# A change to a kernel

A Trainium2 kernel in Tile. Each change is traced through the code before it is run; then its result is given, and at the end why.

## The inputs

From the reference program:

~~~python
kernel_name = 'mk_xattn_seq_d2_seqx_r4_39c4d2'
~~~

The reference program's inputs, by name, type and shape:

~~~text
x: float32 [16, 128, 512]
ctx_2048: float32 [16, 128, 512]
L0_xattn_ln1_w: float32 [512]
L0_xattn_ln1_b: float32 [512]
L0_xattn_ln2_w: float32 [512]
L0_xattn_ln2_b: float32 [512]
L0_xattn_maa_x: float32 [512]
L0_xattn_maa_w1: float32 [512, 160]
L0_xattn_maa_w2: float32 [5, 32, 512]
L0_xattn_maa_stack: float32 [1, 5, 512]
L0_xattn_time_decay: float32 [512]
L0_xattn_td_w1: float32 [512, 64]
L0_xattn_td_w2: float32 [64, 512]
L0_xattn_u: float32 [32, 16, 1]
L0_xattn_Wr: float32 [512, 512]
L0_xattn_Wk: float32 [512, 512]
L0_xattn_Wv: float32 [512, 512]
L0_xattn_Wg: float32 [512, 512]
L0_xattn_Wo: float32 [512, 512]
L0_xattn_gn_w: float32 [512]
L0_xattn_gn_b: float32 [512]
L0_xattn_ffn_maa_k: float32 [512]
L0_xattn_ffn_maa_r: float32 [512]
L0_xattn_Wfk: float32 [512, 512]
L0_xattn_Wfr: float32 [512, 512]
L0_xattn_Wfv: float32 [512, 512]
L1_xattn_Wn: float32 [128, 128]
L1_xattn_bn: float32 [128]
L1_xattn_Wm: float32 [128, 128]
L1_xattn_bm: float32 [128]
L1_xattn_Wl: float32 [128, 128]
L1_xattn_bl: float32 [128]
L1_xattn_Wo: float32 [128, 128]
L1_xattn_bo: float32 [128]
~~~

## The kernel

This version passes the check below.

~~~python
from contextlib import ExitStack, nullcontext
import concourse.bass as bass
import concourse.tile as tile
from concourse import mybir
from concourse._compat import with_exitstack
FP = mybir.dt.float32
FPR = mybir.dt.float32r
I32 = mybir.dt.int32
AF = mybir.ActivationFunctionType
ALU = mybir.AluOpType
AX = mybir.AxisListType
B, L, E, H, S = 16, 128, 512, 32, 16
EPS = 1e-5
(V_LN1W, V_LN1B, V_MAAX, V_TD, V_U, V_GNW, V_GNB, V_LN2W, V_LN2B, V_FMK, V_FMR) = range(11)
NV = 11
n = 2
G = B // n
NT = n * L
PRO = (1, 2, 4, 8, 16)
LEV = (4, 8, 16)
WOFF = {2: 0, 4: 64, 8: 96, 16: 112, 32: 120}
OFF = [0, 1, 2, 3, 4, 4]
ORDER = [3, 4, 2, 1, 0, 5]
DLY = [-0.2, 0.2, 0.0, 0.4, 0.8, 0.4]
EARLY = {0: [0, 1], 1: [2, 3], 2: [4, 5, 6, 7]}
LASTX = 2
@with_exitstack
def rwkv_xattn_kernel(ctx: ExitStack, tc: tile.TileContext, a: dict, out: bass.AP):
    nc = tc.nc
    const = ctx.enter_context(tc.tile_pool(name="const", bufs=1))
    small = ctx.enter_context(tc.tile_pool(name="small", bufs=4))
    ps = ctx.enter_context(tc.tile_pool(name="ps", bufs=1, space=bass.MemoryType.PSUM))
    dr = ctx.enter_context(tc.tile_pool(name="dr", bufs=2, space=bass.MemoryType.DRAM))
    sb = ctx.enter_context(tc.tile_pool(name="sb", bufs=2))
    sb1 = ctx.enter_context(tc.tile_pool(name="sb1", bufs=1))
    xpool = ctx.enter_context(tc.tile_pool(name="xp", bufs=2))
    PSB = dict(bx=2, c=2, pt=1, lv=1, ls=1, la=1)
    def T(tag, g=None, last=None):
        if g == G - 1 and last:
            tag = last
        return dict(tag=tag, bufs=PSB[tag])
    def load(name, shape, dt=FP):
        t = const.tile(shape, dt, name=name)
        nc.sync.dma_start(out=t, in_=a[name])
        return t
    def loadx(g):
        x = xpool.tile([128, n, 512], FP, name="x")
        nc.sync.dma_start(out=x, in_=a["x"][n * g : n * g + n].rearrange("b t e -> t b e"))
        return [x[:, b] for b in range(n)]
    def loadxn(g):
        t = [sb.tile([128, 512], FP, name="xn") for _ in range(n)]
        for b in range(n):
            nc.sync.dma_start(out=t[b], in_=a["x"][n * g + b])
        return t
    x0 = loadxn(0)
    vec = load("vec", [128, NV, 4])
    ident = load("ident", [128, 128])
    st = load("st", [128, 2, 4, B])
    w1 = load("maa_w1", [128, 4, 160])
    LATE = dict(td_w1=[128, 4, 64], td_w2=[128, 512], l1w=[128, 4, 128], l1b=[128, 4], emat=[128, 32], bdm=[128, 8, 16],
                lvm=[128, 3, 16], dgm=[128, 32])
    late = {k: const.tile(v, I32 if k in ("lvm", "dgm") else FP, name=k) for k, v in LATE.items()}
    td1, td2, l1w, l1b, emat, bdm, lvm, dgm = late.values()
    WnT, WmT, Wl, WoT = (l1w[:, i, :] for i in range(4))
    wcT = const.tile([128, 128], FP, name="wcT")
    cb = const.tile([128, 1], FP, name="cb")
    def load_late():
        for k in late:
            nc.sync.dma_start(out=late[k], in_=a[k])
        nc.vector.tensor_scalar(vec[:, V_GNW : V_GNB + 1, :], vec[:, V_GNW : V_GNB + 1, :], 0.5, None, ALU.mult)
        pc = ps.tile([128, 512], FP, name="pc", **T("ls"))
        nc.tensor.matmul(pc[:, 0:128], lhsT=Wl, rhs=WoT, start=True, stop=True)
        nc.tensor.matmul(pc[:, 128:129], lhsT=WoT, rhs=l1b[:, 2:3], start=True, stop=True)
        nc.vector.tensor_copy(wcT, pc[:, 0:128])
        nc.vector.tensor_tensor(cb, pc[:, 128:129], l1b[:, 3:4], ALU.add)
    mhalf = const.tile([128, 1], FP, name="mhalf")
    nc.gpsimd.memset(mhalf, -0.5)
    halft = const.tile([128, 1], FP, name="halft")
    nc.gpsimd.memset(halft, 0.5)
    stk = [const.tile([98, 5, 256], FPR, name=f"sk{i}") for i in range(2)]
    KX = const.tile([128, 4 * n, 8, 64], FP, name="KX")
    VX = const.tile([128, 4, 4, 128], FP, name="VX")
    AM = const.tile([128, n, 32, 32], FP, name="AM")
    PP = const.tile([128, 4, 516], FP, name="PP")
    def clear():
        for sk in stk:
            nc.gpsimd.memset(sk[96:98].bitcast(FP), 1.0)
        nc.gpsimd.memset(PP.rearrange("p a f -> p (a f)"), 0.0)
        nc.gpsimd.memset(KX.rearrange("p a h s -> p (a h s)"), 0.0)
        nc.gpsimd.memset(VX.rearrange("p c q f -> p (c q f)"), 0.0)
        nc.gpsimd.memset(AM.rearrange("p b h s -> p (b h s)"), 0.0)
    D = {}
    def rownorm(dst, xap, tag, how, ssum=None):
        sm = lambda nm, w=1: small.tile([128, w], FP, name=nm, tag=tag + nm)
        rs, nb = sm("rs"), sm("nb")
        lin = lambda o, i, scale, bias: nc.vector.tensor_scalar(o, i, scale, bias, ALU.mult, ALU.add)
        if how == "dve":
            st6, mv = sm("st6", 6), sm("mv", 2)
            nc.vector.bn_stats(st6, xap)
            nc.vector.bn_aggr(mv, st6)
            lin(nb, mv[:, 0:1], -1.0, 0.0)
            lin(rs, mv[:, 1:2], 1.0, EPS)
        else:
            if ssum is None:
                ssum = sm("su")
                nc.scalar.activation(dst, xap, AF.Identity, accum_out=ssum)
            lin(nb, ssum, -1.0 / E, 0.0)
            sq = sm("sq")
            nc.scalar.activation(dst, xap, AF.Square, bias=nb, accum_out=sq)
            lin(rs, sq, 1.0 / E, EPS)
        D["pow"] = nc.gpsimd.tensor_tensor(rs, rs, mhalf[:, 0:1], ALU.pow).ins
        nc.vector.tensor_tensor(nb, nb, rs, ALU.mult)
        nc.scalar.activation(dst, xap, AF.Identity, bias=nb, scale=rs)
    def axpb(dst, x, vi, y):
        for cc in range(4):
            nc.vector.scalar_tensor_tensor(dst[:, cc], x[:, cc], vec[:, vi, cc : cc + 1], y[:, cc], ALU.mult, ALU.add)
    w2s = const.tile([98, 5, 512], FPR, name="w2s")
    def stack_w2():
        a2 = a["maa_w2"].rearrange("p f e -> p (f e)")
        ws = w2s.rearrange("p f e -> p (f e)")
        for i in range(3):
            c = slice(1024 * i, min(1024 * i + 1024, 2560))
            w2 = sb.tile([128, 1024], FP, name="w2", tag="wb")[:, 0 : c.stop - c.start]
            for r in range(3):
                nc.sync.dma_start(out=w2[32 * r : 32 * r + 32], in_=a2[:, c])
            nc.vector.tensor_copy(ws[0:96, c], w2[0:96])
            nc.vector.tensor_tensor(ws[32:64, c], w2[32:64], ws[32:64, c].bitcast(FP), ALU.subtract)
        ms = sb.tile([128, 1024], FP, name="ms", tag="wb")[0:5]
        nc.sync.dma_start(out=ms[:, 0:512], in_=a["maa_stack"].rearrange("p f e -> (p f) e"))
        msh = sb.tile([128, 512], FPR, name="msh", tag="wb")[0:5]
        nc.vector.tensor_copy(msh, ms[:, 0:512])
        msl = sb.tile([128, 512], FPR, name="msl", tag="wc")[0:5]
        nc.vector.tensor_tensor(msl, ms[:, 0:512], msh.bitcast(FP), ALU.subtract)
        msD = dr.tile([2, 5, 512], FP, name="msD", bufs=1)
        nc.sync.dma_start(out=msD[0], in_=msh.bitcast(FP))
        nc.sync.dma_start(out=msD[1], in_=msl.bitcast(FP))
        nc.sync.dma_start(out=w2s[96:98].bitcast(FP), in_=msD)
    wvc = dr.tile([2, 128, 2, 512], FP, name="wvc", bufs=1)
    def center_wv():
        for m2 in range(2):
            wvs = sb.tile([128, 2, 512], FP, name="wvs", tag="wb")
            nc.sync.dma_start(out=wvs, in_=a["Wv"][m2])
            wv = wvs.rearrange("p m (h j) -> p (m h) j", j=16)
            mj = small.tile([128, 64], FP, name="mj", bufs=1)
            nc.vector.tensor_reduce(mj, wv, AX.X, ALU.add)
            nc.vector.tensor_scalar(mj, mj, 1.0 / S, None, ALU.mult)
            nc.vector.tensor_tensor(wv, wv, mj[:, :, None].to_broadcast([128, 64, 16]), ALU.subtract)
            nc.sync.dma_start(out=wvc[m2], in_=wvs)
    JORD = [0, 3, 1, 2, 4]
    def norm_T(xs, sidx, vw, vb, g, xT, how, ssum):
        xn = []
        for b in range(n):
            t = xs[b] if how == "dve" else sb.tile([128, 512], FP, name="xn")
            rownorm(t, xs[b], "ln", how, ssum[b])
            xn.append(t)
        nc.gpsimd.tensor_copy(xT[:, :, :, 0], st[:, sidx, :, n * g : n * g + n])
        for c0 in range(0, 4, 2):
            pt = ps.tile([128, 2, n, 128], FP, name="pt", **T("pt"))
            for c in range(2):
                for b in range(n):
                    nc.tensor.transpose(pt[:, c, b], xn[b][:, 128 * (c0 + c) : 128 * (c0 + c) + 128], ident)
            for c in range(2):
                cc = c0 + c
                nc.scalar.activation(xT[:, cc, :, 1:129], pt[:, c], AF.Identity,
                                     bias=vec[:, vb, cc : cc + 1], scale=vec[:, vw, cc : cc + 1])
    def wpair(nm, m2):
        late = nm in ("Wo", "Wfk", "Wfr", "Wfv")
        t = sb.tile([128, 2, 512], FP, name="wb", tag="wc" if late else "wb", bufs=2)
        nc.sync.dma_start(out=t, in_=wvc[m2] if nm == "Wv" else a[nm][m2])
        return t
    def proj(nm, xm, m2):
        pj = ps.tile([128, 2, NT], FP, name="pj", **T("bx"))
        wb = wpair(nm, m2).rearrange("p m (c f) -> p m c f", c=4)
        for m in range(2):
            for cc in range(4):
                nc.tensor.matmul(pj[:, m], lhsT=wb[:, m, cc, :], rhs=xm[:, cc], start=cc == 0, stop=cc == 3)
        return pj.rearrange("p c (b t) -> p c b t", b=n)
    def stageB(g):
        D.setdefault(g, {})
        yield
        x = x0 if g == 0 else loadxn(g)
        xaT = sb.tile([128, 4, n, 129], FP, name="xaT")
        norm_T(x, 1, V_LN1W, V_LN1B, g, xaT, "dve", (None, None))
        yield
        sx = sb.tile([128, 4, n, 128], FP, name="sx")
        nc.vector.tensor_tensor(sx, xaT[:, :, :, 0:128], xaT[:, :, :, 1:129], ALU.subtract)
        xq = sb1.tile([128, 4, n, 128], FP, name="xq", tag="gt")
        axpb(xq, sx, V_MAAX, xaT[:, :, :, 1:129])
        if g == 0:
            with tc.issue_after(D["pow"]):
                clear()
            stack_w2()
            load_late()
        p1 = ps.tile([128, 2, NT], FP, name="p1", **T("bx"))
        for k, f in enumerate((128, 32)):
            for cc in range(4):
                nc.tensor.matmul(p1[0:f, k], lhsT=w1[:, cc, 128 * k : 128 * k + f], rhs=xq[:, cc], start=cc == 0,
                                 stop=cc == 3)
        hl = sb1.tile([128, 2, 2, NT], FPR, name="thhl", tag="gt")
        th = sb.tile([128, 2, NT], FP, name="th", tag="xn")
        for k, f in enumerate((128, 32)):
            nc.scalar.activation(th[0:f, k], p1[0:f, k], AF.Tanh)
            nc.scalar.copy(hl[0:f, 0, k], th[0:f, k])
            nc.vector.tensor_tensor(hl[0:f, 1, k], th[0:f, k], hl[0:f, 0, k].bitcast(FP), ALU.subtract)
        sk = stk[g % 2]
        for i, f in enumerate(JORD):
            src = slice(32 * (f % 4), 32 * (f % 4) + 32)
            nc.vector.tensor_copy(sk[0:32, f], hl[src, 0, f // 4])
            nc.scalar.copy(sk[32:64, f], hl[src, 0, f // 4])
            (nc.vector.tensor_copy if i % 2 else nc.scalar.copy)(sk[64:96, f], hl[src, 1, f // 4])
        D[g].update(xaT=xaT, sx=sx)
        if g == 0:
            center_wv()
        yield
    def stageB2(g):
        d = D[g]
        xaT, sx, sk = d["xaT"], d["sx"], stk[g % 2]
        mixed = {}
        def mix(j):
            t = mixed.pop(j) if j in mixed else mix_(j)
            i = JORD.index(j)
            if i < 4:
                mixed[JORD[i + 1]] = mix_(JORD[i + 1])
            return t
        def mix_(j):
            xm = sb.tile([128, 4, n, 128], FP, name="xm", tag="xm")
            for c2 in range(2):
                px = ps.tile([128, 2, NT], FP, name="px", **T("bx"))
                for c in range(2):
                    cc = 2 * c2 + c
                    nc.tensor.matmul(px[:, c], lhsT=w2s[:, j, 128 * cc : 128 * cc + 128], rhs=sk[:, j],
                                     start=True, stop=True)
                sl = slice(2 * c2, 2 * c2 + 2)
                nc.vector.tensor_tensor(xm[:, sl], px.rearrange("p c (b t) -> p c b t", b=n), sx[:, sl], ALU.mult)
                nc.vector.tensor_tensor(xm[:, sl], xm[:, sl], xaT[:, sl, :, 1:129], ALU.add)
            return xm
        def do_w():
            xm = mix(1)
            pd = ps.tile([128, L], FP, name="pd", **T("bx"))
            for cc in range(4):
                for b in range(n):
                    nc.tensor.matmul(pd[64 * b : 64 * b + 64], lhsT=td1[:, cc, :], rhs=xm[:, cc, b], start=cc == 0,
                                     stop=cc == 3)
            dt = sb1.tile([128, L], FP, name="dt")
            nc.scalar.activation(dt, pd, AF.Tanh)
            w = sb1.tile([128, 4, n, 128], FP, name="w")
            pw = [ps.tile([128, 4, L], FP, name="pw", **T("bx")) for _ in range(n)]
            for m in range(4):
                for b in range(n):
                    f = slice(64 * b, 64 * b + 64)
                    nc.tensor.matmul(pw[b][:, m], lhsT=td2[f, 128 * m : 128 * m + 128], rhs=dt[f], start=True, stop=True)
            for m in range(4):
                for b in range(n):
                    nc.scalar.activation(w[:, m, b], pw[b][:, m], AF.Exp, bias=vec[:, V_TD, m : m + 1])
            nc.scalar.activation(w, w, AF.Exp, scale=-1.0)
            d["w"] = w
        def chan(nm, j, name):
            xm = mix(j)
            t = sb.tile([128, 4, n, 128], FP, name=name)
            for m2 in range(2):
                nc.scalar.copy(t[:, 2 * m2 : 2 * m2 + 2], proj(nm, xm, m2))
            d[name] = t
        def do_v():
            xm = mix(2)
            wbs = [wpair("Wv", m2) for m2 in range(2)]
            vt = sb.tile([128, n, 512], FP, name="vt")
            for b in range(n):
                pv = ps.tile([128, 512], FP, name="pv", **T("bx"))
                for m in range(4):
                    nc.tensor.matmul(pv, lhsT=xm[:, m, b], rhs=wbs[m // 2][:, m % 2], start=m == 0, stop=m == 3)
                nc.scalar.copy(vt[:, b], pv)
            d["vt"] = vt
            vD = d["vD"] = dr.tile([128, n, 512], FP, name="vD")
            nc.sync.dma_start(out=vD, in_=vt)
        def do_g():
            xm = mix(4)
            gt = sb1.tile([128, 4, n, 128], FP, name="gt", tag="gt")
            for m2 in range(2):
                pj4 = proj("Wg", xm, m2)
                sl = slice(2 * m2, 2 * m2 + 2)
                nc.scalar.activation(gt[:, sl], pj4, AF.Tanh, scale=0.5)
                nc.vector.scalar_tensor_tensor(gt[:, sl], gt[:, sl], 1.0, pj4, ALU.add, ALU.mult)
            gD = dr.tile([128, 4, n, 128], FP, name="gD", bufs=4)
            d["last"] = nc.sync.dma_start(out=gD, in_=gt)
            d["gD"] = gD
        for j in JORD:
            (lambda: chan("Wk", 0, "k"), do_w, do_v, lambda: chan("Wr", 3, "r"), do_g)[j]()
            yield
    def stageR(g):
        d = D[g]
        k, r, w, vt = d["k"], d["r"], d["w"], d["vt"]
        wl = sb1.tile([128, 4 * n, 124], FP, name="wl")
        src = w.rearrange("p c b t -> p (c b) t")
        for m in PRO:
            v = src.rearrange("p a (k s) -> p a k s", s=2)
            dst = wl[:, :, WOFF[2 * m] : WOFF[2 * m] + 64 // m]
            nc.vector.tensor_tensor(dst, v[:, :, :, 0], v[:, :, :, 1], ALU.mult)
            src = dst
        kf, rf = (t.rearrange("p c b t -> p (c b) t") for t in (k, r))
        s0 = sb1.tile([128, n, 4, 16], FP, name="s0")
        nc.sync.dma_start(out=s0.rearrange("p b c j -> p (b c j)"), in_=a["s0"][g])
        sm = small.tile([128, n, 4], FP, name="sm")
        nc.vector.tensor_reduce(sm, s0, AX.X, ALU.add)
        nc.vector.tensor_scalar(sm, sm, 1.0 / S, None, ALU.mult)
        nc.vector.tensor_tensor(s0, s0, sm[:, :, :, None].to_broadcast([128, n, 4, 16]), ALU.subtract)
        dg = PP.rearrange("p a (s q) -> p a s q", s=4)
        four = lambda t, b, o, k: t[:, :, b].rearrange("p a (q s) -> p a s q", s=4)[:, :, o : o + k]
        ru = sb1.tile([128, 4, n, 128], FP, name="ru", tag="at")
        for cc in range(4):
            nc.scalar.activation(ru[:, cc], r[:, cc], AF.Identity, scale=vec[:, V_U, cc : cc + 1])
        def pairs(b):
            tt = lambda o, x, y: nc.vector.tensor_tensor(o, x, y, ALU.mult)
            tt(dg[:, :, :, 0:128:4], four(ru, b, 0, 4), four(k, b, 0, 4))
            tt(dg[:, :, 0:3, 1:129:4], four(r, b, 1, 3), four(k, b, 0, 3))
            kw = sb1.tile([128, 4, 2, 32], FP, name="kw")
            tt(kw, four(k, b, 0, 2), four(w, b, 1, 2))
            tt(dg[:, :, 0:2, 2:129:4], four(r, b, 2, 2), kw)
            tt(kw[:, :, 0], kw[:, :, 0], w[:, :, b, 2:128:4])
            tt(dg[:, :, 0, 3:129:4], r[:, :, b, 3:128:4], kw[:, :, 0])
            pq = ps.tile([128, 512], FP, name="pq", **T("lv"))
            for cc in range(4):
                nc.tensor.matmul(pq[32 * cc : 32 * cc + 32], lhsT=emat, rhs=PP[:, cc, 0:512], start=True, stop=True)
            pc = sb1.tile([128, 512], FP, name="pc4", tag="kt")
            nc.scalar.copy(pc, pq)
            p4 = ps.tile([128, 4, 4, 32], FP, name="p4", **T("pt"))
            for q in range(4):
                nc.tensor.transpose(p4[:, q].rearrange("p c h -> p (c h)"), pc[:, 128 * q : 128 * q + 128], ident)
            for cc in range(4):
                nc.vector.copy_predicated(
                    AM[:, b, 8 * cc : 8 * cc + 8].rearrange("p h (q s) -> p h q s", s=4),
                    dgm.rearrange("p (q s) -> p q s", s=4)[:, None].to_broadcast([128, 8, 8, 4]),
                    p4[:, :, cc, 0:8].rearrange("p s h -> p h s")[:, :, None].to_broadcast([128, 8, 8, 4]))
        def expand(li):
            m = LEV[li]
            ks = sb1.tile([128, 4 * n, 64], FP, name="ks", tag="sq")
            nc.scalar.copy(ks.rearrange("p a (q m) -> p a q m", m=m),
                           kf.rearrange("p a (q s m) -> p a q s m", s=2, m=m)[:, :, :, 0])
            for h in range(8):
                p = slice(16 * h, 16 * h + 16)
                nc.sync.dma_start(out=KX[p, :, h], in_=ks[p])
        def wblock(m, half):
            if m == 1:
                return w.rearrange("p c b (q s) -> p (c b) q s", s=2)[:, :, :, half : half + 1]
            v = wl[:, :, WOFF[m] : WOFF[m] + 128 // m].rearrange("p a (q s) -> p a q s", s=2)[:, :, :, half : half + 1]
            return v if m == 1 else v.to_broadcast([128, 4 * n, 64 // m, m])
        def decay(t, m, half):
            v = t.rearrange("p a (q s m) -> p a q s m", s=2, m=m)[:, :, :, half]
            nc.vector.tensor_tensor(v, v, wblock(m, 1 - half), ALU.mult)
        for b in range(n):
            pairs(b)
            yield
        decay(kf, 1, 0)
        decay(kf, 2, 0)
        expand(0)
        decay(kf, 4, 0)
        decay(rf, 1, 1)
        decay(rf, 2, 1)
        yield
        for li, m in enumerate(LEV):
            pl = []
            for b in range(n):
                t = ps.tile([128, 512], FP, name="pl", **T("lv"))
                for cc in range(4):
                    for c in range(4):
                        cs = slice(32 * c, 32 * c + 32)
                        nc.tensor.matmul(t[cs, 128 * cc : 128 * cc + 128], lhsT=r[:, cc, b, cs],
                                         rhs=KX[:, n * cc + b, :, 16 * c : 16 * c + 16], start=True, stop=True)
                nc.vector.copy_predicated(
                    AM[:, b].rearrange("p h (q s m) -> p h q s m", s=2, m=m)[:, :, :, 0],
                    lvm[:, li].rearrange("p (q m) -> p q m", m=m)[:, None].to_broadcast([128, 32, 16 // m, m]),
                    t.rearrange("p (h q m) -> p h q m", h=32, m=m))
                yield
            decay(rf, m, 1)
            if li < 2:
                expand(li + 1)
                decay(kf, 2 * m, 0)
            yield
        y = sb1.tile([128, n, 512], FP, name="y")
        var = small.tile([128, n, 32], FP, name="var", bufs=2)
        for b in range(n):
            for q in range(4):
                nc.sync.dma_start(out=VX[32 * q : 32 * q + 32, :, q],
                                  in_=d["vD"][:, b, 128 * q : 128 * q + 128].rearrange("(c s) f -> s c f", s=32))
            pk = ps.tile([128, 512], FP, name="pk", **T("pt"))
            for cc in range(4):
                nc.tensor.transpose(pk[:, 128 * cc : 128 * cc + 128], k[:, cc, b], ident)
            kt = sb1.tile([128, 512], FP, name="kt")
            nc.scalar.copy(kt, pk)
            Sx = sb1.tile([128, 4, 4, 8, 16], FP, name="Sx")
            Sc = s0[:, b, :, None, :].to_broadcast([128, 4, 4, 16])
            def spread(c, src):
                o = Sx[:, c].rearrange("p m (a q) j -> p m a (q j)", a=2)
                nc.vector.tensor_tensor(o, src, bdm.rearrange("p (a q) j -> p a (q j)", a=2)[:, None].to_broadcast([128, 4, 2, 64]), ALU.mult)
            nc.vector.tensor_tensor(Sx[:, 0], s0[:, b, :, None, :].to_broadcast([128, 4, 8, 16]),
                                    bdm[:, None].to_broadcast([128, 4, 8, 16]), ALU.mult)
            vb = vt[:, b].rearrange("p (q x j) -> p x q j", q=4, x=8)
            yield
            for c in range(3):
                cs = slice(32 * c, 32 * c + 32)
                pu = ps.tile([128, 4, 4, 16], FP, name="pu", **T("lv"))
                for cc in range(4):
                    for hf in range(2):
                        f = slice(64 * hf, 64 * hf + 64)
                        nc.tensor.matmul(pu[f, cc], lhsT=kt[cs, 128 * cc + 64 * hf : 128 * cc + 64 * hf + 64],
                                         rhs=vb[cs, 2 * cc + hf], start=True, stop=True)
                wc = wl.rearrange("p (c b) s -> p c b s", b=n)[:, :, b, WOFF[32] + c]
                Sn = sb.tile([128, 4, 4, 16], FP, name="Sn")
                nc.vector.tensor_tensor(Sn, Sc, wc[:, :, None, None].to_broadcast([128, 4, 4, 16]), ALU.mult)
                nc.vector.tensor_tensor(Sn, Sn, pu, ALU.add)
                spread(c + 1, Sn.rearrange("p m q j -> p m (q j)")[:, :, None].to_broadcast([128, 4, 2, 64]))
                Sc = Sn
                yield
            at = sb1.tile([128, 8, 128], FP, name="at")
            for x4 in range(2):
                pa = ps.tile([128, 4, 128], FP, name="pa", **T("pt"))
                for x in range(4):
                    nc.tensor.transpose(pa[:, x], AM[:, b, 4 * (4 * x4 + x) : 4 * (4 * x4 + x) + 4].rearrange("p h s -> p (h s)"), ident)
                nc.scalar.copy(at[:, 4 * x4 : 4 * x4 + 4], pa)
            yield
            po = ps.tile([128, 512], FP, name="po", **T("lv"))
            for cc in range(4):
                for c in range(4):
                    cs = slice(32 * c, 32 * c + 32)
                    nc.tensor.matmul(po[cs, 128 * cc : 128 * cc + 128], lhsT=r[:, cc, b, cs],
                                     rhs=Sx[:, c, cc].rearrange("p h j -> p (h j)"), start=True, stop=True)
                for x in (2 * cc, 2 * cc + 1):
                    for c in range(4):
                        cs = slice(32 * c, 32 * c + 32)
                        nc.tensor.matmul(po[cs, 64 * x : 64 * x + 64], lhsT=at[:, x, cs],
                                         rhs=VX[:, c, :, 16 * x : 16 * x + 16], start=False, stop=True,
                                         skip_group_check=True)
            yield
            nc.scalar.copy(y[:, b], po)
            sq = sb1.tile([128, 512], FP, name="sq")
            nc.scalar.activation(sq, y[:, b], AF.Square)
            nc.vector.tensor_reduce(var[:, b], sq.rearrange("p (h j) -> p h j", j=16), AX.X, ALU.add)
            yield
        v, t, rs = (small.tile([128, n, 32], FP, name=q, bufs=2) for q in ("gv", "gt", "gr"))
        nc.vector.tensor_scalar(v, var, 1.0 / S, EPS, ALU.mult, ALU.add)
        nc.vector.tensor_scalar(t.bitcast(I32), v.bitcast(I32), 1, None, ALU.logical_shift_right)
        nc.vector.tensor_scalar(rs.bitcast(I32), t.bitcast(I32), -1, 0x5F3759DF, ALU.mult, ALU.add)
        for _ in range(4):
            nc.vector.tensor_tensor(t, rs, rs, ALU.mult)
            nc.vector.scalar_tensor_tensor(t, t, -0.5, v, ALU.mult, ALU.mult)
            nc.vector.scalar_tensor_tensor(rs, t, 1.5, rs, ALU.add, ALU.mult)
        y4 = y.rearrange("p b (h j) -> p (b h) j", j=16)
        nc.vector.tensor_tensor(y4, y4, rs.rearrange("p b h -> p (b h)")[:, :, None].to_broadcast([128, n * 32, 16]), ALU.mult)
        d["y"] = y
        yield
    def behind(g):
        return tc.issue_after(D[g]["last"].ins) if g < G else nullcontext()
    def stageC(g):
        d = D[g]
        with behind(g + 1):
            x = d["x"] = loadx(g)
            wo = [wpair("Wo", m2) for m2 in range(2)]
        d["ssum"] = [None, None]
        yT = sb1.tile([128, 4, n, 128], FP, name="yT")
        gt = sb1.tile([128, 4, n, 128], FP, name="gt2", tag="xk2")
        nc.sync.dma_start(out=gt, in_=d["gD"])
        for b in range(n):
            pt = ps.tile([128, 4, 128], FP, name="py", **T("pt"))
            for m in range(4):
                nc.tensor.transpose(pt[:, m], d["y"][:, b, 128 * m : 128 * m + 128], ident)
            for m in range(4):
                nc.scalar.activation(yT[:, m, b], pt[:, m], AF.Identity, bias=vec[:, V_GNB, m : m + 1],
                                     scale=vec[:, V_GNW, m : m + 1])
        nc.vector.tensor_tensor(yT, yT, gt, ALU.mult)
        xcT = sb1.tile([128, 4, n, 129], FP, name="xcT")
        sx2 = sb1.tile([128, 4, n, 128], FP, name="sx2")
        xk2 = sb1.tile([128, 4, n, 128], FP, name="xk2")
        def tokmajor(wname, act, use, wbs=None):
            wbs = wbs or [wpair(wname, m2) for m2 in range(2)]
            for b in range(n):
                pt = ps.tile([128, 512], FP, name="ptk", **T("c"))
                for m in range(4):
                    nc.tensor.matmul(pt, lhsT=act[:, m, b], rhs=wbs[m // 2][:, m % 2], start=m == 0, stop=m == 3)
                use(b, pt)
        def add(b, y, nm):
            su = small.tile([128, 1], FP, name=nm)
            nc.vector.scalar_tensor_tensor(x[b], y, 1.0, x[b], ALU.mult, ALU.add, accum_out=su)
            return su
        ssum = [None, None]
        def use_o(b, p):
            ssum[b] = add(b, p, "su2")
        tokmajor("Wo", yT, use_o, wo)
        yield
        norm_T(x, 0, V_LN2W, V_LN2B, g, xcT, "act", ssum)
        xc = xcT[:, :, :, 1:129]
        nc.vector.tensor_tensor(sx2, xcT[:, :, :, 0:128], xc, ALU.subtract)
        axpb(xk2, sx2, V_FMK, xc)
        axpb(sx2, sx2, V_FMR, xc)
        yield
        kk = sb1.tile([128, 4, n, 128], FP, name="kk", tag="yT")
        for m2 in range(2):
            pj = ps.tile([128, 2, NT], FP, name="pj", **T("c"))
            wb = wpair("Wfk", m2).rearrange("p m (c f) -> p m c f", c=4)
            for m in range(2):
                for cc in range(4):
                    nc.tensor.matmul(pj[:, m], lhsT=wb[:, m, cc, :], rhs=xk2[:, cc], start=cc == 0, stop=cc == 3)
            q = kk[:, 2 * m2 : 2 * m2 + 2]
            nc.scalar.activation(q, pj.rearrange("p c (b t) -> p c b t", b=n), AF.Relu)
            nc.scalar.activation(q, q, AF.Square)
        yield
        def use_r(b, p):
            t = sx2[:, :, b]
            nc.scalar.activation(t, p.rearrange("p (c t) -> p c t", c=4), AF.Tanh, scale=0.5)
            nc.scalar.activation(t, t, AF.Identity, scale=0.5, bias=halft)
        tokmajor("Wfr", sx2, use_r)
        yield
        def use_f(b, p):
            r = sx2[:, :, b]
            nc.vector.tensor_tensor(r, r, p.rearrange("p (c t) -> p c t", c=4), ALU.mult)
            xv = x[b].rearrange("p (c t) -> p c t", c=4)
            su = small.tile([128, 1], FP, name="su3")
            nc.vector.scalar_tensor_tensor(xv, r, 1.0, xv, ALU.mult, ALU.add, accum_out=su)
            d["ssum"][b] = su
        tokmajor("Wfv", kk, use_f)
        yield
    def inorm(xap, tag, how, ssum=None, tile_=dict(tag="l1n", bufs=1)):
        xn = sb.tile([128, 512], FP, name="l1n", **tile_)
        rownorm(xn, xap, tag, how, ssum)
        return xn
    def context(g, b):
        i = b % 2
        xs = sb1.tile([128, 512], FP, name="xs", tag=("yT", "xk2")[i])
        nc.sync.dma_start(out=xs, in_=a["ctx"][n * g + b])
        xsn = inorm(xs, "xs", "dve", None, dict(tag="e", bufs=2))
        mv = sb1.tile([128, 1024], FP, name="MVe", tag=("xcT", "sx2")[i])
        pm = ps.tile([128, 512], FP, name="pm", **T("ls"))
        nc.tensor.matmul(pm, lhsT=WmT, rhs=xsn, start=True, stop=True)
        nc.scalar.activation(mv[:, 0:512], pm, AF.Identity, bias=l1b[:, 1:2])
        pV = ps.tile([128, 512], FP, name="pV", **T("la"))
        for sc in range(4):
            sl = slice(128 * sc, 128 * sc + 128)
            nc.tensor.matmul(pV[:, sl], lhsT=xs[:, sl], rhs=wcT, start=True, stop=True)
        nc.scalar.copy(mv[:, 512:1024], pV)
        mvD = dr.tile([128, 1024], FP, name="mvD", bufs=16)
        nc.sync.dma_start(out=mvD, in_=mv)
        D.setdefault(g, {}).setdefault("mvD", []).append(mvD)
    def stageE(gs):
        for g in gs:
            for b in range(n):
                context(g, b)
                yield
    def stageX(g):
        d = D[g]
        d["MV"] = []
        for b in range(n):
            if g == G - 1:
                mv = sb.tile([128, 1024], FP, name="MVl", tag="xm")
            else:
                mv = sb.tile([128, 1024], FP, name="MV")
            with behind(g + 2):
                nc.sync.dma_start(out=mv, in_=d["mvD"][b])
            d["MV"].append(mv)
            yield
    def stageLb(g, b):
        d = D[g]
        xb = d["x"][b]
        mv = d["MV"][b]
        Mm, Vc = mv[:, 0:512], mv[:, 512:1024].rearrange("p (c t) -> p c t", c=4)
        xh = inorm(xb, "xh", "act", d["ssum"][b])
        pn = ps.tile([128, 512], FP, name="pn", **T("ls", g, ("pt", "bx")[b]))
        nc.tensor.matmul(pn, lhsT=WnT, rhs=xh, start=True, stop=True)
        Mn = sb.tile([128, 512], FP, name="Mn")
        nc.scalar.activation(Mn, pn, AF.Identity, bias=l1b[:, 0:1])
        for tt in range(4):
            tsl = slice(128 * tt, 128 * tt + 128)
            pS = ps.tile([128, 512], FP, name="pS", **T("ls", g, ("c", "lv")[b]))
            nc.tensor.matmul(pS, lhsT=Mn[:, tsl], rhs=Mm, start=True, stop=True)
            nm = small.tile([128, 3], FP, name="nm")
            nc.vector.tensor_reduce(nm[:, 0:1], pS, AX.X, ALU.max, negate=True)
            e = sb.tile([128, 512], FP, name="e")
            nc.scalar.activation(e, pS, AF.Exp, bias=nm[:, 0:1], accum_out=nm[:, 1:2])
            nc.vector.reciprocal(nm[:, 2:3], nm[:, 1:2])
            nc.scalar.activation(e, e, AF.Identity, scale=nm[:, 2:3])
            pA = ps.tile([128, 4, 128], FP, name="pA", **T("la", g, ("ls", "la")[b]))
            for sc in range(4):
                nc.tensor.transpose(pA[:, sc], e[:, 128 * sc : 128 * sc + 128], ident)
            AT = sb1.tile([128, 4, 128], FP, name="AT")
            nc.scalar.copy(AT, pA)
            pO = ps.tile([128, 128], FP, name="pO", **T("la", g, ("pt", "bx")[b]))
            for sc in range(4):
                nc.tensor.matmul(pO, lhsT=Vc[:, sc], rhs=AT[:, sc], start=sc == 0, stop=sc == 3)
            nc.vector.scalar_tensor_tensor(xb[:, tsl], pO, cb, xb[:, tsl], ALU.add, ALU.add)
            yield
        nc.sync.dma_start(out=out[n * g + b], in_=xb)
        yield
    def stageL(g):
        gens = [stageLb(g, b) for b in range(n)]
        while gens:
            for q in list(gens):
                try:
                    next(q)
                except StopIteration:
                    gens.remove(q)
            yield
    def interleave(streams):
        live = [[0, cnt, gen, dl, key] for gen, cnt, dl, key in streams]
        while live:
            live.sort(key=lambda s: s[3] + s[0] / s[1])
            s = next(s for s in live if all((q, s[4][1]) in done for q in NEED[s[4][0]]))
            try:
                next(s[2])
                s[0] += 1
            except StopIteration:
                live.remove(s)
                done.add(s[4])
    ST = [(stageB, 3), (stageB2, 5), (stageR, 30), (stageC, 5), (stageL, 6), (stageX, 2)]
    NEED = [(), (0,), (1,), (2,), (3, 5), (), ()]
    done = set()
    def step_of(k, g):
        if k == 5 and g == G - 1:
            return g + LASTX
        return g + OFF[k]
    for step in range(G + max(OFF)):
        streams = []
        for k in ORDER:
            for g in range(G):
                if step_of(k, g) == step:
                    streams.append((ST[k][0](g), ST[k][1], DLY[k], (k, g)))
        if step in EARLY:
            gs = EARLY[step]
            streams.append((stageE(gs), 2 * len(gs), 1, (6, step)))
        interleave(streams)
def _prep(np, inp):
    f = lambda nm: np.asarray(inp[nm])
    def rows(w):
        return w.reshape(4, 128, -1).transpose(1, 0, 2)
    def pairs(w):
        return w.reshape(2, 2, 128, 512).transpose(0, 2, 1, 3)
    def blocks(w):
        return pairs(w.reshape(4, 128, 4, 128).transpose(2, 1, 0, 3).reshape(4, 128, 512))
    L0 = lambda nm: f("L0_xattn_" + nm)
    L1 = lambda nm: f("L1_xattn_" + nm)
    r = {}
    r["x"] = f("x")
    ctx = f("ctx_2048")
    r["ctx"] = ctx
    for nm in ("Wk", "Wr", "Wg", "Wfk"):
        r[nm] = blocks(L0(nm).T)
    r["Wv"] = pairs(L0("Wv").T.reshape(512, 8, 4, 16).transpose(0, 2, 1, 3).reshape(512, 512))
    for nm in ("Wo", "Wfr", "Wfv"):
        r[nm] = pairs(L0(nm).T)
    r["maa_w1"] = rows(L0("maa_w1"))
    r["td_w1"] = rows(L0("td_w1"))
    r["td_w2"] = np.concatenate([L0("td_w2")] * 2)
    r["maa_w2"] = L0("maa_w2").transpose(1, 0, 2)
    r["maa_stack"] = L0("maa_stack").reshape(1, 5, 512)
    vs = [L0("ln1_w"), L0("ln1_b"), L0("maa_x"), L0("time_decay"), L0("u").reshape(512), L0("gn_w"),
          L0("gn_b"), L0("ln2_w"), L0("ln2_b"), L0("ffn_maa_k"), L0("ffn_maa_r")]
    r["vec"] = np.stack(vs).reshape(NV, 4, 128).transpose(2, 0, 1)
    r["st"] = ctx[:, 0:2].reshape(B, 2, 4, 128).transpose(3, 1, 2, 0)
    s0 = ctx[:, 2:18].reshape(G, n, 4, 8, 16, 16)
    r["s0"] = s0.transpose(0, 3, 4, 1, 2, 5).reshape(G, 128, n * 64)
    r["l1w"] = np.stack([L1("Wn").T, L1("Wm").T, L1("Wl"), L1("Wo").T], axis=1)
    r["l1b"] = np.stack([L1("bn"), L1("bm"), L1("bl"), L1("bo")], axis=1)
    r["ident"] = np.eye(128, dtype=np.float32)
    p = np.arange(128)
    r["emat"] = (p[:, None] // 16 == np.arange(32)).astype(np.float32)
    r["bdm"] = np.repeat(r["emat"][:, 0:8, None], 16, 2)
    t = p % 32
    q = np.arange(16)
    lv = []
    for m in LEV:
        s = q // m * 2 * m + q % m
        lv.append((t[:, None] // (2 * m) == s // (2 * m)) & (t[:, None] % (2 * m) >= m))
    r["lvm"] = np.stack(lv, 1).astype(np.int32)
    r["dgm"] = (t[:, None] // 4 == np.arange(32) // 4).astype(np.int32)
    return {k: np.ascontiguousarray(v) for k, v in r.items()}
def kernel(**inputs):
    import numpy as _np
    import concourse.bacc as _bacc
    import concourse.tile as _tile
    from concourse import mybir as _mybir
    from concourse.bass_utils import run_bass_kernel_spmd as _run
    nc = _bacc.Bacc("TRN2", target_bir_lowering=False, num_devices=1, dynamic_dma_scratch_size=1024)
    arrays, args = {}, {}
    for name, v in _prep(_np, inputs).items():
        arrays[f"in_{name}_dram"] = v
        args[name] = nc.dram_tensor(f"in_{name}_dram", v.shape, _mybir.dt.from_np(v.dtype), kind="ExternalInput").ap()
    o = nc.dram_tensor("out_0_dram", (B, L, E), FP, kind="ExternalOutput").ap()
    with _tile.TileContext(nc, schedule_with_timeline_sim=True) as tc:
        rwkv_xattn_kernel(tc, args, o)
    r = _run(nc, [arrays], core_ids=[0])
    return r.results[0]["out_0_dram"]
~~~

## The check

Each version is built for the chip and then run in the instruction-level simulator with its race detector on. The run must end, and the outputs must be finite and agree with the reference within bounds. A version can fail by a data race, a semaphore race, a deadlock, NaN or inf, wrong values, a read of memory that it has not written, or a refusal by the build. The simulator fills memory that was never written with NaN and refuses most reads of bytes that still belong to an earlier tile. Tile gives a tile its slot at its first write; tiles of one tag take their slots in the order in which the code first writes them, while other ready work may be reordered; a deadlock over slots is found when the kernel is built. The race detector takes semaphore waits and drains, with what follows from them, as order. Queue order serves between TensorE's matmuls and transposes, except in the row-tile case below; on another engine it does not order a compute instruction's write after an earlier compute instruction's read, whatever the distance. It also counts as data races, when nothing orders them, two engines on one PSUM bank and 32-partition quadrant, reads included; two matmuls from different row tiles of one tiling mode into one bank and quadrant; and two Pool instructions in which different Q7 cores both read or both write the same 16 partitions, the cores being counted from each operand's start partition. A wait on an engine's compute instruction covers its earlier compute instructions. Most reads of SBUF or PSUM bytes last written under another tensor's name are refused, padding included.

## Change 1, to the kernel above

~~~diff
--- before.py
+++ after.py
@@ -34,7 +34,7 @@
     sb = ctx.enter_context(tc.tile_pool(name="sb", bufs=2))
     sb1 = ctx.enter_context(tc.tile_pool(name="sb1", bufs=1))
     xpool = ctx.enter_context(tc.tile_pool(name="xp", bufs=2))
-    PSB = dict(bx=2, c=2, pt=1, lv=1, ls=1, la=1)
+    PSB = dict(bx=2, c=2, lv=2, ls=1, la=1)
     def T(tag, g=None, last=None):
         if g == G - 1 and last:
             tag = last
@@ -155,7 +155,7 @@
             xn.append(t)
         nc.gpsimd.tensor_copy(xT[:, :, :, 0], st[:, sidx, :, n * g : n * g + n])
         for c0 in range(0, 4, 2):
-            pt = ps.tile([128, 2, n, 128], FP, name="pt", **T("pt"))
+            pt = ps.tile([128, 2, n, 128], FP, name="pt", **T("c"))
             for c in range(2):
                 for b in range(n):
                     nc.tensor.transpose(pt[:, c, b], xn[b][:, 128 * (c0 + c) : 128 * (c0 + c) + 128], ident)
@@ -191,23 +191,27 @@
                 clear()
             stack_w2()
             load_late()
-        p1 = ps.tile([128, 2, NT], FP, name="p1", **T("bx"))
-        for k, f in enumerate((128, 32)):
-            for cc in range(4):
-                nc.tensor.matmul(p1[0:f, k], lhsT=w1[:, cc, 128 * k : 128 * k + f], rhs=xq[:, cc], start=cc == 0,
-                                 stop=cc == 3)
+        p1 = ps.tile([128, 2, NT], FP, name="p1", **T("c"))
+        for cc in range(4):
+            nc.tensor.matmul(p1[:, 0], lhsT=w1[:, cc, 0:128], rhs=xq[:, cc], start=cc == 0, stop=cc == 3)
+        for cc in range(4):
+            for q in range(4):
+                nc.tensor.matmul(p1[32 * q : 32 * q + 32, 1, 0:64], lhsT=w1[:, cc, 128:160],
+                                 rhs=xq[:, cc, q // 2, 64 * (q % 2) : 64 * (q % 2) + 64], start=cc == 0, stop=cc == 3)
         hl = sb1.tile([128, 2, 2, NT], FPR, name="thhl", tag="gt")
         th = sb.tile([128, 2, NT], FP, name="th", tag="xn")
-        for k, f in enumerate((128, 32)):
-            nc.scalar.activation(th[0:f, k], p1[0:f, k], AF.Tanh)
-            nc.scalar.copy(hl[0:f, 0, k], th[0:f, k])
-            nc.vector.tensor_tensor(hl[0:f, 1, k], th[0:f, k], hl[0:f, 0, k].bitcast(FP), ALU.subtract)
+        for k, f in enumerate((NT, 64)):
+            nc.scalar.activation(th[:, k, 0:f], p1[:, k, 0:f], AF.Tanh)
+            nc.scalar.copy(hl[:, 0, k, 0:f], th[:, k, 0:f])
+            nc.vector.tensor_tensor(hl[:, 1, k, 0:f], th[:, k, 0:f], hl[:, 0, k, 0:f].bitcast(FP), ALU.subtract)
         sk = stk[g % 2]
-        for i, f in enumerate(JORD):
-            src = slice(32 * (f % 4), 32 * (f % 4) + 32)
-            nc.vector.tensor_copy(sk[0:32, f], hl[src, 0, f // 4])
-            nc.scalar.copy(sk[32:64, f], hl[src, 0, f // 4])
-            (nc.vector.tensor_copy if i % 2 else nc.scalar.copy)(sk[64:96, f], hl[src, 1, f // 4])
+        for i, j in enumerate(JORD):
+            for q in range(4 if j == 4 else 1):
+                src, c = (slice(32 * q, 32 * q + 32), slice(64 * q, 64 * q + 64)) if j == 4 else (slice(32 * j, 32 * j + 32), slice(0, NT))
+                o = slice(0, c.stop - c.start)
+                nc.vector.tensor_copy(sk[0:32, j, c], hl[src, 0, j // 4, o])
+                nc.scalar.copy(sk[32:64, j, c], hl[src, 0, j // 4, o])
+                (nc.vector.tensor_copy if (i + q) % 2 else nc.scalar.copy)(sk[64:96, j, c], hl[src, 1, j // 4, o])
         D[g].update(xaT=xaT, sx=sx)
         if g == 0:
             center_wv()
@@ -322,7 +326,7 @@
                 nc.tensor.matmul(pq[32 * cc : 32 * cc + 32], lhsT=emat, rhs=PP[:, cc, 0:512], start=True, stop=True)
             pc = sb1.tile([128, 512], FP, name="pc4", tag="kt")
             nc.scalar.copy(pc, pq)
-            p4 = ps.tile([128, 4, 4, 32], FP, name="p4", **T("pt"))
+            p4 = ps.tile([128, 4, 4, 32], FP, name="p4", **T("lv"))
             for q in range(4):
                 nc.tensor.transpose(p4[:, q].rearrange("p c h -> p (c h)"), pc[:, 128 * q : 128 * q + 128], ident)
             for cc in range(4):
@@ -360,16 +364,18 @@
             pl = []
             for b in range(n):
                 t = ps.tile([128, 512], FP, name="pl", **T("lv"))
+                pl.append(t)
                 for cc in range(4):
                     for c in range(4):
                         cs = slice(32 * c, 32 * c + 32)
                         nc.tensor.matmul(t[cs, 128 * cc : 128 * cc + 128], lhsT=r[:, cc, b, cs],
                                          rhs=KX[:, n * cc + b, :, 16 * c : 16 * c + 16], start=True, stop=True)
+            yield
+            for b in range(n):
                 nc.vector.copy_predicated(
                     AM[:, b].rearrange("p h (q s m) -> p h q s m", s=2, m=m)[:, :, :, 0],
                     lvm[:, li].rearrange("p (q m) -> p q m", m=m)[:, None].to_broadcast([128, 32, 16 // m, m]),
-                    t.rearrange("p (h q m) -> p h q m", h=32, m=m))
-                yield
+                    pl[b].rearrange("p (h q m) -> p h q m", h=32, m=m))
             decay(rf, m, 1)
             if li < 2:
                 expand(li + 1)
@@ -381,7 +387,7 @@
             for q in range(4):
                 nc.sync.dma_start(out=VX[32 * q : 32 * q + 32, :, q],
                                   in_=d["vD"][:, b, 128 * q : 128 * q + 128].rearrange("(c s) f -> s c f", s=32))
-            pk = ps.tile([128, 512], FP, name="pk", **T("pt"))
+            pk = ps.tile([128, 512], FP, name="pk", **T("lv"))
             for cc in range(4):
                 nc.tensor.transpose(pk[:, 128 * cc : 128 * cc + 128], k[:, cc, b], ident)
             kt = sb1.tile([128, 512], FP, name="kt")
@@ -395,24 +401,31 @@
                                     bdm[:, None].to_broadcast([128, 4, 8, 16]), ALU.mult)
             vb = vt[:, b].rearrange("p (q x j) -> p x q j", q=4, x=8)
             yield
-            for c in range(3):
-                cs = slice(32 * c, 32 * c + 32)
-                pu = ps.tile([128, 4, 4, 16], FP, name="pu", **T("lv"))
+            pu = [ps.tile([128, 4, 4, 16], FP, name="pu", **T("lv")) for _ in range(2)]
+            def gains(cs_):
                 for cc in range(4):
                     for hf in range(2):
                         f = slice(64 * hf, 64 * hf + 64)
-                        nc.tensor.matmul(pu[f, cc], lhsT=kt[cs, 128 * cc + 64 * hf : 128 * cc + 64 * hf + 64],
-                                         rhs=vb[cs, 2 * cc + hf], start=True, stop=True)
+                        for c in cs_:
+                            cs = slice(32 * c, 32 * c + 32)
+                            nc.tensor.matmul(pu[c][f, cc], lhsT=kt[cs, 128 * cc + 64 * hf : 128 * cc + 64 * hf + 64],
+                                             rhs=vb[cs, 2 * cc + hf], start=True, stop=True)
+            gains((0, 1))
+            yield
+            for c in range(3):
                 wc = wl.rearrange("p (c b) s -> p c b s", b=n)[:, :, b, WOFF[32] + c]
                 Sn = sb.tile([128, 4, 4, 16], FP, name="Sn")
                 nc.vector.tensor_tensor(Sn, Sc, wc[:, :, None, None].to_broadcast([128, 4, 4, 16]), ALU.mult)
-                nc.vector.tensor_tensor(Sn, Sn, pu, ALU.add)
+                nc.vector.tensor_tensor(Sn, Sn, pu[c], ALU.add)
+                if c == 0:
+                    pu.append(ps.tile([128, 4, 4, 16], FP, name="pu", **T("lv")))
+                    gains((2,))
                 spread(c + 1, Sn.rearrange("p m q j -> p m (q j)")[:, :, None].to_broadcast([128, 4, 2, 64]))
                 Sc = Sn
                 yield
             at = sb1.tile([128, 8, 128], FP, name="at")
             for x4 in range(2):
-                pa = ps.tile([128, 4, 128], FP, name="pa", **T("pt"))
+                pa = ps.tile([128, 4, 128], FP, name="pa", **T("lv"))
                 for x in range(4):
                     nc.tensor.transpose(pa[:, x], AM[:, b, 4 * (4 * x4 + x) : 4 * (4 * x4 + x) + 4].rearrange("p h s -> p (h s)"), ident)
                 nc.scalar.copy(at[:, 4 * x4 : 4 * x4 + 4], pa)
@@ -459,7 +472,7 @@
         gt = sb1.tile([128, 4, n, 128], FP, name="gt2", tag="xk2")
         nc.sync.dma_start(out=gt, in_=d["gD"])
         for b in range(n):
-            pt = ps.tile([128, 4, 128], FP, name="py", **T("pt"))
+            pt = ps.tile([128, 4, 128], FP, name="py", **T("c"))
             for m in range(4):
                 nc.tensor.transpose(pt[:, m], d["y"][:, b, 128 * m : 128 * m + 128], ident)
             for m in range(4):
@@ -561,7 +574,7 @@
         mv = d["MV"][b]
         Mm, Vc = mv[:, 0:512], mv[:, 512:1024].rearrange("p (c t) -> p c t", c=4)
         xh = inorm(xb, "xh", "act", d["ssum"][b])
-        pn = ps.tile([128, 512], FP, name="pn", **T("ls", g, ("pt", "bx")[b]))
+        pn = ps.tile([128, 512], FP, name="pn", **T("ls", g, ("lv", "bx")[b]))
         nc.tensor.matmul(pn, lhsT=WnT, rhs=xh, start=True, stop=True)
         Mn = sb.tile([128, 512], FP, name="Mn")
         nc.scalar.activation(Mn, pn, AF.Identity, bias=l1b[:, 0:1])
@@ -580,7 +593,7 @@
                 nc.tensor.transpose(pA[:, sc], e[:, 128 * sc : 128 * sc + 128], ident)
             AT = sb1.tile([128, 4, 128], FP, name="AT")
             nc.scalar.copy(AT, pA)
-            pO = ps.tile([128, 128], FP, name="pO", **T("la", g, ("pt", "bx")[b]))
+            pO = ps.tile([128, 128], FP, name="pO", **T("la", g, ("lv", "bx")[b]))
             for sc in range(4):
                 nc.tensor.matmul(pO, lhsT=Vc[:, sc], rhs=AT[:, sc], start=sc == 0, stop=sc == 3)
             nc.vector.scalar_tensor_tensor(xb[:, tsl], pO, cb, xb[:, tsl], ALU.add, ALU.add)
~~~

### Trace

1. Hunks in order.
- `PSB`: tag "pt" is removed and "lv" goes to 2 slots.
- `norm_T`: `pt` moves to "c".
- `stageB`: `p1` moves to "c". The 32-wide group becomes four quadrant groups of 64 columns, and the tanh, copy and `sk` copies are re-indexed.
- `pairs`: `p4` moves to "lv".
- Level loop: both `pl` tiles are written, then a yield, then both are read.
- `pk` moves to "lv".
- `pu`: two tiles live at once, a third after `c == 0`.
- `pa` moves to "lv", `py` to "c".
- `stageLb`, last group: `pn` and `pO` of b=0 move to "lv".

2. PSUM space: bx 2 + c 2 + lv 2 + ls 1 + la 1 = 8 banks. `pt` is 2·2·128·4 = 2048 B, `p1` is 2·256·4 = 2048 B, and `pu` is 256 B padded to one bank. No `T("pt")` remains in the diff's result. SBUF shapes are unchanged.

3. `p1` accumulation. Group k=0 writes columns 0:256 on 128 partitions, cc 0..3, and finishes first. Then cc=0, q=0..3 write partitions 32q:32q+32, columns 256:320, with `start=True`. The Trainium skill, "PSUM — Partial Sum Buffer", states that a first matmul clears bits, not data, over the bank on the quadrants it writes. So q=1 leaves q=0's bits alone, and the finished k=0 data survives. For cc=1..3 each quadrant adds where its bits are set. All four use K=128, so they are column tiles and not row tiles. The outputs start at 0/32/64/96, which are legal positions. The sums come out right.

4. Token mapping. q=0 takes b=0 tokens 0:64, q=1 b=0 64:128, q=2 b=1 0:64, q=3 b=1 64:128. The flat index b·128+t equals 64q+t'. For j=4 the copy has `c = slice(64q, 64q+64)`, `src = 32q:32q+32` and `o = 0:64`, so `sk[:, 4, 64:128]` gets q=1, which matches. For j=0..3, `src = 32j`, `c = o = 0:256` and `j // 4 = 0`, as before.

5. Unwritten reads. The tanh reads `p1[:, 0, 0:256]` and `p1[:, 1, 0:64]`, both written on all 128 partitions. `th` and `hl` are read only over `0:f`, and `hl[.., 1, 0:64]` is what the j=4 copies read. The subtraction's two SBUF inputs both start at partition 0. The new copies are single-input, 32 partitions, starting on a quadrant boundary. Columns 320:512 of `p1` are never read.

6. Tag "c" now serves stageB and stageC. Is a "c" tile held across a yield? `pt`, `p1`, `py`, `ptk` and `pj` are each written and read inside one segment. A slot cycle would need a reader that depends on a later "c" tile. `p1`'s readers need `th` (tag "xn"), and the copies behind them need `hl` (tag "gt"). The previous holders of those are `xn` tiles, read by earlier transposes, and `xq`, read by the `p1` matmuls themselves. `hl` waits for all of `xq`'s readers. The last of those, the q-groups, write the same `p1` tile and need no new slot. The chain ends there.

7. Level loop. `pl[0]` and `pl[1]` take both "lv" slots across the yield. Who else asks for "lv"? Only stageR and the last stageL do. `OFF[2] = 2` gives one stageR per step, and `interleave` finishes each step's streams. stageR(7) runs at step 9 and stageL(7) at step 11, so no foreign "lv" tile falls inside the yield. Do the matmuls depend on the delayed copies? They read `r` and `KX`, and `copy_predicated` writes `AM`. `decay(rf, m, 1)` and `expand(li + 1)` still follow both batches' matmuls, ordered by Tile's dependencies. The values are unchanged.

8. `pairs`: `pq` takes slot A and `p4` slot B. The next `pq` waits for `scalar.copy(pc, pq)`, and `pc` (tag "kt", one slot) waits for the previous transposes into `p4`, which precede it. No cycle forms.

9. `pu` slots, per b. The sequence is `pk`, `pu[0]`, `pu[1]`, `pu[2]`, `pa`, `pa`, `po`. `pu[1]` needs `pk` released. `pk`'s reader is `scalar.copy(kt, pk)`, which the gains need anyway. `pu[0]` and `pu[1]` together need the previous `po` released, and that follows `scalar.copy(y[:, b], po)`. `pu[2]` needs one slot: `pu[0]` is released after `tensor_tensor(Sn, Sn, pu[c], ALU.add)` at c=0, which stands just before `pu.append`. That add does not depend on `pu[2]`, so the wait resolves.

10. Row tiles, the main suspicion. `lhsT=kt[cs, ...]` with c=0,1,2 uses rows 0, 32, 64. `pu[0]` and `pu[1]` are both live, so they lie in distinct banks and the interleaved matmuls do not collide. Could `pu[2]` (row 64) share a bank with an unfinished row tile? It takes `pu[0]`'s bank after the VectorE add, which waited on all row-0 matmuls. If it took `pu[1]`'s bank, it would wait for the c=1 add likewise. Either way a semaphore chain separates them. In the second batch `pu[0]` reuses a bank released through a ScalarE reader. Within one tile every matmul has the same row and `start=True, stop=True`, on disjoint columns or partitions.

11. `Sn` has two slots. c=0, 1, 2 read `pu[0]`, `pu[1]`, `pu[2]`, and c=2 reuses c=0's slot after c=1's multiply has read it. `gains((2,))` indexes `pu[2]` after the append.

12. Last stageL: b=0 uses `pn` "lv", `pS` "c", `pA` "ls", `pO` "lv". b=1 uses `pn` "bx", `pS` "lv", `pA` "la", `pO` "bx". The "lv" order is `pn`(0), `pO`(0), `pS`(1), `pO`(0), `pS`(1), and so on. Each is read in its own segment. `pO`(0) is released by the add into `xb`, and `pS`(1) by the Exp. The `e` and `AT` slots it then needs were freed by earlier code. No stageC runs at step 11.

13. The yield count in the level loop falls from 3 to 2 per level, and one is added per b, so stageR has one yield fewer. The constant 30 only weights the sort. Cross-stream SBUF tags: stageE uses "yT", "xk2", "xcT", "sx2" and "e" at steps 0–2, before stageC first runs at step 3. "wb" and "gt" belong to stageB and stageB2, whose keys and delays are unchanged. "kt", "at" and "sq" are stageR's own, so the shift reorders no shared tag.

14. Weighing. No certain fault was found. The residual risk is a slot deadlock from the new sharing of "c", for which step 6 found no cycle. The riskiest new access is the row-tiled `pu` writes. Distinct live tiles and `tensor_tensor(Sn, Sn, pu[c], ALU.add)` ahead of `gains((2,))` close it. The version should pass.

Verdict before the run: it passes the check (chance of passing: 80 in 100).

### Result

The version passed the check. It also gave the right result on a Trainium2 chip.

## Why change 1 passed

A near version failed with a data race:

~~~text
PsumBankConflict: PSUM bank conflict (core 0): PE WRITE(pu_1078) and the earlier PE WRITE(pu_1078) both use PSUM bank 7, partitions 0-31, and nothing orders them: the earlier instruction is PE instruction #361 and engine PE is only synchronized with PE instructions through #357. PSUM collision: two Tensor Engine matmuls from different row tiles (stationary operands at SBUF partitions 0 and 32, tiling mode 32x64) write the same PSUM bank quadrant (partitions 0-63 and 0-63) without ordering. The PE array runs different row tiles of one tiling mode concurrently; on trn2 this is NRT error 1004 (PSUM_COLLISION) at 4 or more fp32 columns per matmul and silently wrong sums at 1-2 columns.
[cut]
~~~

From that version to this one:

~~~diff
--- before.py
+++ after.py
@@ -402,13 +402,14 @@
             vb = vt[:, b].rearrange("p (q x j) -> p x q j", q=4, x=8)
             yield
-            pu2 = [ps.tile([128, 2, 4, 4, 16], FP, name="pu", **T("lv")) for _ in range(2)]
-            pu = [pu2[0][:, 0], pu2[0][:, 1], pu2[1][:, 0]]
-            for cc in range(4):
-                for hf in range(2):
-                    f = slice(64 * hf, 64 * hf + 64)
-                    for c in range(3):
-                        cs = slice(32 * c, 32 * c + 32)
-                        nc.tensor.matmul(pu[c][f, cc], lhsT=kt[cs, 128 * cc + 64 * hf : 128 * cc + 64 * hf + 64],
-                                         rhs=vb[cs, 2 * cc + hf], start=True, stop=True)
+            pu = [ps.tile([128, 4, 4, 16], FP, name="pu", **T("lv")) for _ in range(2)]
+            def gains(cs_):
+                for cc in range(4):
+                    for hf in range(2):
+                        f = slice(64 * hf, 64 * hf + 64)
+                        for c in cs_:
+                            cs = slice(32 * c, 32 * c + 32)
+                            nc.tensor.matmul(pu[c][f, cc], lhsT=kt[cs, 128 * cc + 64 * hf : 128 * cc + 64 * hf + 64],
+                                             rhs=vb[cs, 2 * cc + hf], start=True, stop=True)
+            gains((0, 1))
             yield
             for c in range(3):
@@ -417,4 +418,7 @@
                 nc.vector.tensor_tensor(Sn, Sc, wc[:, :, None, None].to_broadcast([128, 4, 4, 16]), ALU.mult)
                 nc.vector.tensor_tensor(Sn, Sn, pu[c], ALU.add)
+                if c == 0:
+                    pu.append(ps.tile([128, 4, 4, 16], FP, name="pu", **T("lv")))
+                    gains((2,))
                 spread(c + 1, Sn.rearrange("p m q j -> p m (q j)")[:, :, None].to_broadcast([128, 4, 2, 64]))
                 Sc = Sn
~~~

The exposed place is the `pu` matmuls. With `lhsT=kt[cs, ...]`, c = 0, 1, 2 start at SBUF partitions 0, 32 and 64, so each c is a different row tile. The deciding rule is in the near version's message and in the Trainium skill, "PSUM — Partial Sum Buffer", which agree: writes from different row tiles of one tiling mode into one bank and quadrant must be ordered, and queue order does not do it.

The near version set `pu = [pu2[0][:, 0], pu2[0][:, 1], pu2[1][:, 0]]`, so c=0 and c=1 were halves of one tile. The message names this: two writes to `pu_1078` in bank 7, stationary operands at partitions 0 and 32, tiling mode 32x64, output partitions 0-63.

Here `pu = [ps.tile(...) for _ in range(2)]` gives c=0 and c=1 separate live tiles, hence separate banks. The third tile is first written by `gains((2,))`, and with both "lv" slots taken it waits for a release. That release follows `tensor_tensor(Sn, Sn, pu[c], ALU.add)` on VectorE, which waited for the row-0 matmuls.

The original kernel had the same matmul, protected by one `pu` tile per c on a one-slot tag, each waiting for the previous add. The correct chip run agrees with this reading for the schedule that was built.

The trace in hindsight. Step 2 gives one size wrong: `pu` is [128, 4, 4, 16] in fp32, which is 256 elements or 1024 B per partition, not 256 B; it is padded to one bank either way, so the count of 8 banks stands. Step 9 says that `pu[0]` and `pu[1]` together need the previous `po` released, which holds for b=1 only; for b=0 the "lv" tile ahead of `pk` is `pl[1]`, released by `copy_predicated`, and no cycle follows. The other steps hold in their conclusions. Step 10 decided it: distinct live tiles for rows 0 and 32, and a slot release through the VectorE add before row 64 writes. The rest of the recount agrees: 8 banks, 2048 B for `pt` and `p1`, and three levels losing one yield each against two gained, one fewer in all. Step 9's release of `pu[0]` is what lets the third tile in. The pass settles the doubt left in steps 6 and 14, a slot deadlock over the shared "c" tag, since the build would have found it. No step rested on left-out lines.

To carry over. When a change interleaves matmuls of one tiling mode whose `lhsT` starts at different 32-partition offsets and whose outputs cover the same quadrants, check that each offset writes its own live PSUM tile, or reuses a bank only after a wait or an explicit drain that orders the earlier matmuls, such as the wait for another engine's read of the earlier result.
